# Reordering each engine's per-head schedule in the attention block (PE scores, DVE, ScalarE and GpSimd steps)

A Trainium2 kernel in raw Bass, reviewed for correctness before it was run.

## The reference

~~~python
import numpy as np
import jax
import jax.numpy as jnp
def _softmax(x, axis=-1):
    return jax.nn.softmax(x, axis=axis)
def _gelu(x):
    return jax.nn.gelu(x, approximate=True)
def _silu(x):
    return jax.nn.silu(x)
def _sigmoid(x):
    return jax.nn.sigmoid(x)
def _layernorm(x, axis=-1, eps=1e-05):
    m = jnp.mean(x, axis=axis, keepdims=True)
    v = jnp.var(x, axis=axis, keepdims=True)
    return (x - m) / jnp.sqrt(v + eps)
def _scatter_add(tgt, idx, src, axis=0):
    return tgt.at[idx].add(src)
def _segment_sum(src, seg, n):
    return jax.ops.segment_sum(src, seg, n)
kernel_name = 'mk_adaln_d1_jaxref_r4_e1bc7a'
def setup_inputs(seed: int=0):
    np.random.seed(seed)
    _w = jnp.asarray
    def _L0_attn_setup():
        import jax, jax.numpy as jnp
        import numpy as np
        B, S, HID = (4, 256, 256)
        H, D = (16, 64)
        NEG_INF = -10000000000.0
        def rope_alternate(inputs, position, min_timescale=1.0, max_timescale=10000.0):
            d = inputs.shape[-1]
            half = d // 2
            fraction = 2.0 * jnp.arange(half, dtype=jnp.float32) / d
            timescale = min_timescale * (max_timescale / min_timescale) ** fraction
            sinusoid = position[:, :, None, None] / timescale
            sin, cos = (jnp.sin(sinusoid), jnp.cos(sinusoid))
            first, second = jnp.split(inputs, 2, axis=-1)
            return jnp.concatenate([(first * cos - second * sin).astype(inputs.dtype), (second * cos + first * sin).astype(inputs.dtype)], axis=-1)
        key = jax.random.key(seed)
        k1, k2, k3 = jax.random.split(key, 3)
        x = jax.random.normal(k1, (B, S, HID), dtype=jnp.float32)
        wqkv = jax.random.normal(k2, (HID, 3 * H * D), dtype=jnp.float32) * (1.0 / np.sqrt(HID))
        wo = jax.random.normal(k3, (H * D, HID), dtype=jnp.float32) * (1.0 / np.sqrt(H * D))
        return {'x': x, 'wqkv': wqkv, 'wo': wo}
    _L0_attn_in = _L0_attn_setup()
    def _L0_ffn_setup():
        import jax, jax.numpy as jnp
        import numpy as np
        NUM_EXPERTS = 8
        HIDDEN = 256
        FFN = 1024
        BATCH = 2
        SEQ = 512
        key = jax.random.key(seed)
        k_x, k_g, k_u, k_d = jax.random.split(key, 4)
        scale_in = 1.0 / np.sqrt(HIDDEN)
        scale_mid = 1.0 / np.sqrt(FFN)
        return {'hidden_states': jax.random.normal(k_x, (BATCH, SEQ, HIDDEN), dtype=jnp.float32), 'Wg': jax.random.normal(k_g, (NUM_EXPERTS, HIDDEN, FFN), dtype=jnp.float32) * scale_in, 'Wu': jax.random.normal(k_u, (NUM_EXPERTS, HIDDEN, FFN), dtype=jnp.float32) * scale_in, 'Wd': jax.random.normal(k_d, (NUM_EXPERTS, FFN, HIDDEN), dtype=jnp.float32) * scale_mid}
    _L0_ffn_in = _L0_ffn_setup()
    _L0_c = _w((lambda *s: np.random.randn(*s).astype(np.float32) * 0.05)(8, 256))
    _L0_wmod = _w((lambda *s: np.random.randn(*s).astype(np.float32) * 0.05)(256, 6 * 256) * 256 ** (-0.5))
    _d = {'L0_attn_x': _L0_attn_in['x'], 'L0_attn_wqkv': _L0_attn_in['wqkv'], 'L0_attn_wo': _L0_attn_in['wo'], 'L0_ffn_Wg': _L0_ffn_in['Wg'], 'L0_ffn_Wu': _L0_ffn_in['Wu'], 'L0_ffn_Wd': _L0_ffn_in['Wd'], 'L0_c': _L0_c, 'L0_wmod': _L0_wmod}
    _x0 = _d['L0_attn_x']
    _d['L0_attn_x'] = jax.random.normal(jax.random.fold_in(jax.random.key(seed), 1), (8, 512, 256), dtype=_x0.dtype)
    del _x0
    return _d
def reference(L0_attn_x, L0_attn_wqkv, L0_attn_wo, L0_ffn_Wg, L0_ffn_Wu, L0_ffn_Wd, L0_c, L0_wmod):
    def _L0_attn_ref(x, wqkv, wo):
        import jax, jax.numpy as jnp
        import numpy as np
        B, S, HID = (4, 256, 256)
        H, D = (16, 64)
        NEG_INF = -10000000000.0
        def rope_alternate(inputs, position, min_timescale=1.0, max_timescale=10000.0):
            d = inputs.shape[-1]
            half = d // 2
            fraction = 2.0 * jnp.arange(half, dtype=jnp.float32) / d
            timescale = min_timescale * (max_timescale / min_timescale) ** fraction
            sinusoid = position[:, :, None, None] / timescale
            sin, cos = (jnp.sin(sinusoid), jnp.cos(sinusoid))
            first, second = jnp.split(inputs, 2, axis=-1)
            return jnp.concatenate([(first * cos - second * sin).astype(inputs.dtype), (second * cos + first * sin).astype(inputs.dtype)], axis=-1)
        b, s, _ = x.shape
        qkv = jnp.einsum('bsh,hf->bsf', x, wqkv).reshape(b, s, 3, H, D)
        q, k, v = (qkv[:, :, 0], qkv[:, :, 1], qkv[:, :, 2])
        pos = jnp.broadcast_to(jnp.arange(s, dtype=jnp.float32)[None, :], (b, s))
        q = rope_alternate(q, pos)
        k = rope_alternate(k, pos)
        q = q / jnp.sqrt(jnp.float32(D)).astype(q.dtype)
        logits = jnp.einsum('bqhd,bkhd->bhqk', q, k)
        causal = jnp.where(jnp.tril(jnp.ones((s, s), dtype=bool))[None, None], 0.0, NEG_INF).astype(logits.dtype)
        probs = jax.nn.softmax(logits + causal, axis=-1)
        ctx = jnp.einsum('bhqk,bkhd->bqhd', probs, v).reshape(b, s, H * D)
        return jnp.einsum('bsf,fh->bsh', ctx, wo)
    def _L0_ffn_ref(hidden_states, Wg, Wu, Wd):
        import jax, jax.numpy as jnp
        import numpy as np
        NUM_EXPERTS = 8
        HIDDEN = 256
        FFN = 1024
        BATCH = 2
        SEQ = 512
        B, S, H = hidden_states.shape
        x = hidden_states.reshape(-1, H)
        def expert_step(acc, w):
            wg, wu, wd = w
            h = jax.nn.silu(x @ wg) * (x @ wu)
            return (acc + h @ wd, None)
        acc, _ = jax.lax.scan(expert_step, jnp.zeros_like(x), (Wg, Wu, Wd))
        return acc.reshape(B, S, H)
    x = L0_attn_x
    mod = (_silu(L0_c) @ L0_wmod).reshape(L0_c.shape[0], 6, 1, -1)
    sa, ca, ga, sb, cb, gb = (mod[:, 0], mod[:, 1], mod[:, 2], mod[:, 3], mod[:, 4], mod[:, 5])
    ga = (2 * (ga >= 0) - 1) * jnp.maximum(jnp.abs(ga), 0.25)
    gb = (2 * (gb >= 0) - 1) * jnp.maximum(jnp.abs(gb), 0.25)
    h = _layernorm(x, axis=-1) * (1 + ca) + sa
    x = x + ga * _L0_attn_ref(h, L0_attn_wqkv, L0_attn_wo)
    h = _layernorm(x, axis=-1) * (1 + cb) + sb
    x = x + gb * _L0_ffn_ref(h, L0_ffn_Wg, L0_ffn_Wu, L0_ffn_Wd)
    return x
_drawn_inputs = setup_inputs
def setup_inputs(seed=0):
    import zlib
    import numpy as np
    out = dict(_drawn_inputs(seed))
    spreads = {}
    factors = {}
    for name, (base, spread) in spreads.items():
        noise = np.random.default_rng([zlib.crc32(name.encode()), seed]).standard_normal(out[name].shape)
        drawn = base * np.exp(spread * noise) if base else spread * noise
        out[name] = jnp.asarray(drawn.astype(out[name].dtype))
    for name, factor in factors.items():
        out[name] = (out[name] * factor).astype(out[name].dtype)
    return out
~~~

## The kernel before

This version passed the check below.

Parts that the change does not touch are left out, as marked.

~~~python
import concourse.bass as bass
from concourse import mybir
from contextlib import ExitStack
F32 = mybir.dt.float32
F16 = mybir.dt.float16
I32 = mybir.dt.int32
ACT = mybir.ActivationFunctionType
ALU = mybir.AluOpType
AX = mybir.AxisListType
P = 128
B = 8
S = 512
C = 256
H = 16
D = 64
E = 8
F = 1024
KC = C // P
TT = S // P
G = 4
HG = H // G
CC = H * D // P
FC = F // P
EPS = 1e-5
TINY = 1e-30
EXPONENT = 0x7F800000
H_SCALE = 2.0 ** 13
W_SCALE = 2.0 ** 9
O_SCALE = 2.0 ** 14
QK_SHIFT = 2.0 ** -17
V_SHIFT = 2.0 ** -13
MAX_UNIT = 2.0 ** 15
LOGIT_SCALE = (1.0 / 8.0) / (H_SCALE * W_SCALE * QK_SHIFT) ** 2
ATTN_UNSCALE = 1.0 / (H_SCALE * W_SCALE * V_SHIFT * O_SCALE)
SILU_UNSCALE = 1.0 / (H_SCALE * W_SCALE)
MID_SHIFT = 2.0 ** -19
DOWN_UNSCALE = 1.0 / (H_SCALE * W_SCALE * MID_SHIFT * O_SCALE)
LOG_EXP_SET = 6
WOFF = [0, 512, 896, 1152]
PW = 1280
MASKED = -2.0 ** 15
def flat(ap):
    return ap.rearrange("p a n -> p (a n)")
def three_passes(nc, out, stationary, moving, first, last):
    s, m = stationary, moving
    nc.tensor.matmul(out, s[0], m[0], start=first, stop=False)
    nc.tensor.matmul(out, s[0], m[1], start=False, stop=False)
    return nc.tensor.matmul(out, s[1], m[0], start=False, stop=last)
# ... lines 49 to 58 left out
def adaln_block_kernel(nc, x, wqkv, wo, wg, wu, wd, cT, wmod, cosT, sinT, out, x1_dram, rows_dram):
    ctx = ExitStack()
    with ctx:
        def sb(stack, name, shape, dt=F32):
            return stack.enter_context(nc.sbuf_tensor(name, shape, dt))
        def sem(stack, name):
            return stack.enter_context(nc.semaphore(name))
        bank = [ctx.enter_context(nc.psum_tensor(f"bank{i}", [P, 512], F32)) for i in range(8)]
# ... lines 67 to 84 left out
        wqkv_lo = sb(attn, "wqkv_lo", [P, KC, G, 6 * P], F16)
        wo_hi = sb(attn, "wo_hi", [P, CC, C], F16)
        wo_lo = sb(attn, "wo_lo", [P, CC, C], F16)
        gate_rows = sb(attn, "gate_rows", [P, B, C])
        cos_t = sb(attn, "cos_t", [P, S])
# ... lines 90 to 94 left out
        with ExitStack() as st:
# ... lines 96 to 98 left out
            wqkv_f = sb(st, "wqkv_f", [P, KC * G * 6 * P])
            wo_f = sb(st, "wo_f", [P, CC * C])
            wmod_f = sb(st, "wmod_f", [P, KC, 6 * C])
            c_f = sb(st, "c_f", [P, KC, B])
# ... lines 103 to 272 left out
        with ExitStack() as st:
# ... lines 274 to 288 left out
            ctx32 = sb(st, "ctx32", [P, S])
            ctx_hi = sb(st, "ctx_hi", [P, 2, CC, S], F16)
            ctx_lo = sb(st, "ctx_lo", [P, 2, CC, S], F16)
            x1_t = sb(st, "x1_t", [P, TT, C])
            stats = sb(st, "stats_b", [P, TT, 6])
            names = """pair_full pair_free rope_mul rope_sum rope_hi rope_lo q_stacked k_stacked v_ready v_hi_done v_lo_done
                s_full max_done diag_done st_full exp_done mask_done phi_done plo_done pv_full recip_done ctx_done
                ctx_part ctx_split x_loaded gated x1_done x1_stored bn_done2 agg_done var_done2 rstd_done2 xhat_done2
                h32_done2 hhi_done2 hlo_done2 log_done""".split()
            (pair_full, pair_free, rope_mul, rope_sum, rope_hi, rope_lo, q_stacked, k_stacked, v_ready, v_hi_done, v_lo_done,
             s_full, max_done, diag_done, st_full, exp_done, mask_done, phi_done, plo_done, pv_full, recip_done, ctx_done,
             ctx_part, ctx_split, x_loaded, gated, x1_done, x1_stored, bn_done, agg_done, var_done, rstd_done, xhat_done,
             h32_done, hhi_done, hlo_done, log_done) = (sem(st, n) for n in names)
            rows_out = (sem(st, "q_rows_out"), sem(st, "k_rows_out"))
            Q, K, V = 0, 1, 2
            AHEAD = 5
            STACK = 4 * 16
            pair = (bank[6], bank[7])
            def ready(eng, s, n):
                if not isinstance(n, int) or n > 0:
                    eng.wait_ge(s, n)
            def turn(b, h):
                if isinstance(b, int) and b == 0:
                    return AHEAD + h - h // HG
                return AHEAD + 12 + 15 * (b - 1) + h
# ... lines 314 to 320 left out
            with nc.Block() as block:
                @block.sync
                def _(sp):
                    x_v = x.rearrange("(n p) c -> p n c", p=P)
                    x1_v = x1_dram.rearrange("(n p) c -> p n c", p=P)
                    def stack(b, n, what):
# ... lines 327 to 329 left out
                        sp.wait_ge(rows_out[what], 16 * (G * b + n) + 16)
                        ready(sp, st_full, 3 * (H * b + HG * (n - 1)))
                        for quad in range(4):
                            half = rows_dram[what, quad % 2].rearrange("(i d) l t -> d i l t", i=HG)
# ... lines 334 to 336 left out
                            else:
                                sp.dma_start(k_stack[to, n % 2], half[:, :, quad // 2]).then_inc(k_stacked, 16)
                    def batch(b, first):
                        stack(b, 1, K)
                        stack(b, 2, Q)
                        stack(b, 2, K)
                        stack(b, 3, Q)
                        stack(b, 3, K)
                        if not first:
                            sp.wait_ge(x1_done, 2 * b)
                            sp.dma_start(x1_v[:, bass.ds((b - 1) * TT, TT), :], x1_t[:]).then_inc(x1_stored, 16)
                        stack(b, 4, Q)
                        if not first:
                            sp.wait_ge(x1_stored, 16 * b)
                            sp.wait_ge(xhat_done, b)
# ... lines 352 to 365 left out
                def _(pe):
                    def proj(b, n, what, t):
                        ready(pe, pair_free, t)
                        b, g = ((b + 1) % B, n - G) if n >= G else (b, n)
                        if what in (Q, K):
# ... lines 371 to 377 left out
                            for tt in range(TT):
                                for k in range(KC):
                                    rows = slice(tt * P, (tt + 1) * P)
                                    h = (flat(hT_hi[:, bass.ds(b, 1), k, rows]), flat(hT_lo[:, bass.ds(b, 1), k, rows]))
                                    w = (wqkv_hi[:, k, g, 4 * P:], wqkv_lo[:, k, g, 4 * P:])
                                    last = three_passes(nc, pair[tt // 2][:, (tt % 2) * C:(tt % 2 + 1) * C], h, w,
                                                        k == 0, k == KC - 1)
                        last.then_inc(pair_full, 1)
                    def scores_qk(b, h, qt):
                        par, i = (h // HG) % 2, h % HG
                        if i == 0 and qt == 0:
                            pe.wait_ge(q_stacked, STACK * (G * b + h // HG + 1))
                            pe.wait_ge(k_stacked, STACK * (G * b + h // HG + 1))
                        ready(pe, max_done, TT * (H * b + h) + qt - 1)
                        nc.tensor.matmul(bank[qt % 2][:, 0:(qt + 1) * P], q_stack[:, par, i, 0, qt * P:(qt + 1) * P],
                                         k_stack[:, par, i, 0:(qt + 1) * P], start=True, stop=False)
                        nc.tensor.matmul(bank[qt % 2][:, qt * P:(qt + 1) * P], ident_unit[:], max_mask[:],
                                         start=False, stop=True).then_inc(s_full, 1)
                    def scores_kq(b, h, kt):
                        par, i = (h // HG) % 2, h % HG
                        hh = H * b + h
                        at = 2 * P if kt == 3 else 0
                        to = bank[2 + min(kt, 2)][:, at:at + S - kt * P]
                        rows = slice(kt * P, (kt + 1) * P)
                        if kt < 3:
                            ready(pe, exp_done, 3 * (hh - 1) + kt + 1)
                        if kt == 0:
                            pe.wait_ge(diag_done, hh + 1)
                        nc.tensor.matmul(to, k_stack[:, par, i, rows], q_stack[:, par, i, 0, kt * P:], start=True, stop=False)
                        nc.tensor.matmul(to, k_stack[:, par, i, rows], q_stack[:, par, i, 1, kt * P:], start=False, stop=False)
                        last = nc.tensor.matmul(to, ones15[:], neg_max[:, h % 2, kt * P:], start=False, stop=True)
                        if kt != 2:
                            last.then_inc(st_full, 1)
                    def context(b, h):
                        par, i = (h // HG) % 2, h % HG
                        hh = H * b + h
                        pe.wait_ge(plo_done, hh + 1)
                        if i == 0:
                            pe.wait_ge(v_lo_done, G * b + h // HG + 1)
                        ready(pe, ctx_done, hh)
                        for kt in range(TT):
                            cols = slice(WOFF[kt], WOFF[kt] + S - kt * P)
                            v = (v_hi[:, par, kt * HG + i, :], v_lo[:, par, kt * HG + i, :])
                            last = three_passes(nc, bank[5][:, kt * P:], v, (p_hi[:, h % 2, cols], p_lo[:, h % 2, cols]),
                                                kt == 0, kt == TT - 1)
                        last.then_inc(pv_full, 1)
                    def output(b, half, t):
                        pe.wait_ge(pair_free, t)
                        if half == 0:
                            pe.wait_ge(ctx_split, CC * b + CC)
                        for tt in (2 * half, 2 * half + 1):
                            for c in range(CC):
                                rows = slice(tt * P, (tt + 1) * P)
                                c_part = (flat(ctx_hi[:, bass.ds(b % 2, 1), c, rows]), flat(ctx_lo[:, bass.ds(b % 2, 1), c, rows]))
                                last = three_passes(nc, pair[half][:, (tt % 2) * C:(tt % 2 + 1) * C], c_part,
                                                    (wo_hi[:, c, :], wo_lo[:, c, :]), c == 0, c == CC - 1)
                        last.then_inc(pair_full, 1)
                    def transposes(b, t):
                        pe.wait_ge(xhat_done, b + 1)
                        pe.wait_ge(pair_free, t)
                        for k in range(KC):
                            for tt in range(TT):
                                last = nc.tensor.transpose(pair[k][:, tt * P:(tt + 1) * P], xhat[:, tt, k * P:(k + 1) * P], ident32[:])
                        last.then_inc(pair_full, 1)
                    def batch(b, first):
                        for h in range(H):
                            g = h // HG
                            if not first or h >= 2:
                                context(b, h - 2)
                            scores_qk(b, h + 1, 0)
                            scores_qk(b, h + 1, 1)
                            scores_kq(b, h, 0)
                            scores_qk(b, h + 1, 2)
                            scores_kq(b, h, 1)
                            scores_qk(b, h + 1, 3)
                            scores_kq(b, h, 2)
                            scores_kq(b, h, 3)
                            if h % HG < 3:
                                n, what = ((g + 1, V), (g + 2, Q), (g + 2, K))[h % HG]
                                proj(b, n, what, turn(b, h))
                            elif not first and g < 2:
                                output(b - 1, g, turn(b, h))
                            elif not first and g == 2:
                                transposes(b - 1, turn(b, h))
                    for t, (n, what) in enumerate(((0, Q), (0, K), (1, Q), (1, K), (0, V))):
                        proj(0, n, what, t)
                    for qt in range(TT):
                        scores_qk(0, 0, qt)
                    batch(0, True)
                    with pe.Fori(1, B) as b:
                        batch(b, False)
                    context(B, -2)
                    context(B, -1)
                    for half in range(2):
                        output(B - 1, half, turn(B, half))
                    transposes(B - 1, turn(B, 2))
                @block.vector
                def _(dve):
                    def maxima(b, h):
                        hh = H * b + h
                        for qt in range(TT):
                            dve.wait_ge(s_full, TT * hh + qt + 1)
                            nc.vector.tensor_reduce(row_max[:, h % 2, qt:qt + 1], bank[qt % 2][:, 0:(qt + 1) * P], AX.X,
                                                    ALU.max).then_inc(max_done, 1)
                        dve.wait_ge(max_done, TT * hh + TT)
                        for qt in range(TT):
                            last = nc.vector.tensor_scalar(neg_max[:, h % 2, qt * P:(qt + 1) * P], ident16[:],
                                                           row_max[:, h % 2, qt:qt + 1], -1.0 / MAX_UNIT, ALU.mult, ALU.mult)
                        last.then_inc(diag_done, 1)
                    def release_pair():
                        nc.vector.tensor_copy(spare[:, 0:2], ident16[:, 0:2]).then_inc(pair_free, 1)
                    def rotate(b, n, what, t):
                        r = rope_no(b, n, what)
                        dve.wait_ge(pair_full, t + 1)
                        ready(dve, rope_sum, r)
                        nc.vector.tensor_tensor(rot_part[:, 0, :], pair[0][:], cos_t[:], ALU.mult)
                        nc.vector.tensor_tensor(rot_part[:, 3, :], pair[0][:], sin_t[:], ALU.mult)
                        nc.vector.tensor_tensor(rot_part[:, 1, :], pair[1][:], sin_t[:], ALU.mult)
                        nc.vector.tensor_tensor(rot_part[:, 2, :], pair[1][:], cos_t[:], ALU.mult).then_inc(rope_mul, 1)
                        dve.wait_ge(rope_mul, r + 1)
                        release_pair()
                    def rotated_lo(b, n, what):
                        dve.wait_ge(rope_hi, rope_no(b, n, what) + 1)
                        nc.vector.tensor_tensor(qk_split[:, what, :, 1, :], rot[:], qk_split[:, what, :, 0, :],
                                                ALU.subtract).then_inc(rope_lo, 1)
                    def values_lo(b, n):
                        dve.wait_ge(v_hi_done, G * b + n + 1)
                        for half in range(2):
                            for eo in range(2):
                                to, of = (value_part(v, n % 2, half, eo) for v in (v_lo, v_hi))
                                last = nc.vector.scalar_tensor_tensor(to, value_source(half, eo), V_SHIFT, of, ALU.mult, ALU.subtract)
                        last.then_inc(v_lo_done, 1)
                        dve.wait_ge(v_lo_done, G * b + n + 1)
                        release_pair()
                    def finish_context(b, h):
                        hh = H * b + h
                        mine = slice(0, D) if h % 2 == 0 else slice(D, P)
                        dve.wait_ge(recip_done, hh + 1)
                        nc.vector.tensor_tensor(ctx32[mine, :], bank[5][mine, :], recip[mine, :], ALU.mult).then_inc(ctx_done, 1)
                        if h % 2 == 1:
                            of, c = (b, h // 2) if h >= 0 else (b - 1, h // 2 + CC)
                            hi, lo = (flat(z[:, bass.ds(of % 2, 1), c, :]) for z in (ctx_hi, ctx_lo))
                            n = CC * b + h // 2 + 1
                            dve.wait_ge(ctx_done, hh + 1)
                            nc.vector.tensor_copy(hi, ctx32[:]).then_inc(ctx_part, 1)
                            dve.wait_ge(ctx_part, n)
                            nc.vector.tensor_tensor(lo, ctx32[:], hi, ALU.subtract).then_inc(ctx_split, 1)
                    def residual(b, half, t):
                        tiles = slice(2 * half, 2 * half + 2)
                        scaled = flat(xhat[:, tiles, :])
                        dve.wait_ge(pair_full, t + 1)
                        if half == 0:
                            dve.wait_ge(x_loaded, 16 * b + 16)
                        for j in range(2):
                            last = nc.vector.tensor_tensor(xhat[:, 2 * half + j, :], pair[half][:, j * C:(j + 1) * C],
                                                           flat(gate_rows[:, bass.ds(b, 1), :]), ALU.mult)
                        last.then_inc(gated, 1)
                        dve.wait_ge(gated, 2 * b + half + 1)
                        nc.vector.tensor_tensor(flat(x1_t[:, tiles, :]), scaled, flat(x1_t[:, tiles, :]), ALU.add).then_inc(x1_done, 1)
                        release_pair()
                        dve.wait_ge(x1_done, 2 * b + half + 1)
                        for tt in (2 * half, 2 * half + 1):
                            last = nc.vector.bn_stats(stats[:, tt, :], x1_t[:, tt, :])
                        last.then_inc(bn_done, 1)
                    def statistics(b):
                        dve.wait_ge(v_ready, 2)
                        dve.wait_ge(bn_done, 2 * b + 2)
                        for tt in range(TT):
                            last = nc.vector.bn_aggr(mean_var[:, tt, :], stats[:, tt, :])
                        last.then_inc(agg_done, 1)
                        dve.wait_ge(agg_done, b + 1)
                        nc.vector.tensor_scalar(var_eps[:, 0:TT], mean_var[:, 0:TT, 1], EPS, None, ALU.add).then_inc(var_done, 1)
                    def normalise(b):
                        dve.wait_ge(rstd_done, b + 1)
                        for tt in range(TT):
                            last = nc.vector.tensor_scalar(xhat[:, tt, :], x1_t[:, tt, :], mean_var[:, tt, 0:1], rstd[:, tt:tt + 1],
                                                           ALU.subtract, ALU.mult)
                        last.then_inc(xhat_done, 1)
                    def modulate(b, t, rotations):
                        dve.wait_ge(pair_full, t + 1)
                        dve.wait_ge(rope_sum, rotations)
                        for k in range(KC):
                            normalise_chunk(nc, dve, norm_tiles, pair[k][:], 1, b, k, b * KC + k, h32_done, hhi_done, hlo_done)
                        release_pair()
                    def batch(b, first):
                        for h in range(H):
                            g = h // HG
                            maxima(b, h + 1)
                            if not first or h >= 2:
                                finish_context(b, h - 2)
                            if h % HG == 0:
                                rotated_lo(b, g + 1, K)
                                if not first and g in (1, 2):
                                    residual(b - 1, g - 1, turn(b, h - 1))
                                if not first and g == 3:
                                    modulate(b - 1, turn(b, h - 1), rope_no(b, g + 1, K) + 1)
                            elif h % HG == 1:
                                values_lo(b, g + 1)
                                if not first and g == 2:
                                    statistics(b - 1)
                            elif h % HG == 2:
                                rotate(b, g + 2, Q, turn(b, h - 1))
                                if not first and g == 2:
                                    normalise(b - 1)
                            else:
                                rotated_lo(b, g + 2, Q)
                                rotate(b, g + 2, K, turn(b, h - 1))
                    for t, (n, what) in enumerate(((0, Q), (0, K), (1, Q))):
                        rotate(0, n, what, t)
                        rotated_lo(0, n, what)
                    rotate(0, 1, K, 3)
                    dve.wait_ge(v_ready, 2)
                    values_lo(0, 0)
                    maxima(0, 0)
                    batch(0, True)
                    with dve.Fori(1, B) as b:
                        batch(b, False)
                    finish_context(B, -2)
                    finish_context(B, -1)
                    for half in range(2):
                        residual(B - 1, half, turn(B, half))
                    statistics(B - 1)
                    normalise(B - 1)
                    modulate(B - 1, turn(B, 2), rope_no(B, 1, K) + 1)
                @block.scalar
                def _(act):
                    def exponents(b, h):
                        hh = H * b + h
                        ready(act, plo_done, hh - 1)
                        for j, (bk, w, to) in enumerate(((2, 512, 0), (3, 384, 512), (4, 384, 896))):
                            act.wait_ge(st_full, 3 * hh + j + 1)
                            nc.scalar.activation(p32[:, h % 2, to:to + w], bank[bk][:, 0:w], ACT.Exp,
                                                 scale=logit_scale[:]).then_inc(exp_done, 1)
                    def probs_hi(b, h):
                        hh = H * b + h
                        act.wait_ge(mask_done, hh + 1)
                        ready(act, pv_full, hh - 1)
                        nc.scalar.activation(p_hi[:, h % 2, :], p32[:, h % 2, :], ACT.Copy).then_inc(phi_done, 1)
                    def reciprocals(b, h):
                        hh = H * b + h
                        mine, sums = (slice(0, D), slice(D, P)) if h % 2 == 0 else (slice(D, P), slice(0, D))
                        act.wait_ge(pv_full, hh + 1)
                        ready(act, ctx_done, hh - 1)
                        nc.scalar.activation(recip[mine, :], bank[5][sums, :], ACT.Ln).then_inc(log_done, 1)
                        act.wait_ge(log_done, hh + 1)
                        nc.scalar.activation(recip[mine, :], recip[mine, :], ACT.Exp, scale=-1.0).then_inc(recip_done, 1)
                    def rotated_hi(b, n, what):
                        act.wait_ge(rope_sum, rope_no(b, n, what) + 1)
                        ready(act, q_stacked if what == Q else k_stacked, STACK * (G * b + n))
                        nc.scalar.activation(qk_split[:, what, :, 0, :], rot[:], ACT.Copy).then_inc(rope_hi, 1)
                    def values_hi(b, n, t):
                        act.wait_ge(pair_full, t + 1)
                        ready(act, pv_full, H * b + HG * (n - 1))
                        for half in range(2):
                            for eo in range(2):
                                last = nc.scalar.activation(value_part(v_hi, n % 2, half, eo), value_source(half, eo), ACT.Copy,
                                                            scale=V_SHIFT)
                        last.then_inc(v_hi_done, 1)
                    def batch(b, first):
                        for h in range(H):
                            g = h // HG
                            if not first or h >= 1:
                                probs_hi(b, h - 1)
                            if h % HG == 1:
                                values_hi(b, g + 1, turn(b, h - 1))
                            elif h % HG == 3:
                                rotated_hi(b, g + 2, Q)
                            elif h % HG == 0:
                                rotated_hi(b, g + 1, K)
                            if not first or h >= 2:
                                reciprocals(b, h - 2)
                            exponents(b, h)
                    nc.scalar.add_instruction(mybir.InstLoadActFuncSet(name=nc.get_next_instruction_name(), act_func_set_id=LOG_EXP_SET,
                                                                       engine=mybir.EngineType.Activation))
                    for n, what in ((0, Q), (0, K), (1, Q)):
                        rotated_hi(0, n, what)
                    act.wait_ge(v_ready, 2)
                    values_hi(0, 0, 4)
                    batch(0, True)
                    with act.Fori(1, B) as b:
                        batch(b, False)
                    probs_hi(B, -1)
                    reciprocals(B, -2)
                    reciprocals(B, -1)
                @block.gpsimd
                def _(pool):
                    def mask(b, h):
                        hh = H * b + h
                        pool.wait_ge(exp_done, 3 * hh + 3)
                        nc.gpsimd.tensor_tensor(spare[:, 2:4], ident16[:, 0:2], ident16[:, 0:2], ALU.add)
                        for kt in range(TT):
                            part = p32[:, h % 2, WOFF[kt]:WOFF[kt] + P]
                            last = nc.gpsimd.affine_select(out=part, in_=part, pattern=[[1, P]], compare_op=ALU.is_ge, fill=0.0,
                                                           base=0, channel_multiplier=-1)
                        last.then_inc(mask_done, 1)
                    def probs_lo(b, h):
                        hh = H * b + h
                        pool.wait_ge(phi_done, hh + 1)
                        nc.gpsimd.tensor_tensor(p_lo[:, h % 2, :], p32[:, h % 2, :], p_hi[:, h % 2, :], ALU.subtract).then_inc(plo_done, 1)
                    def rotate_sum(b, n, what):
                        r = rope_no(b, n, what)
                        pool.wait_ge(rope_mul, r + 1)
                        ready(pool, rope_lo, r)
                        nc.gpsimd.tensor_tensor(rot[:, 0, :], rot_part[:, 0, :], rot_part[:, 1, :], ALU.subtract)
                        nc.gpsimd.tensor_tensor(rot[:, 1, :], rot_part[:, 2, :], rot_part[:, 3, :], ALU.add).then_inc(rope_sum, 1)
                    def batch(b, first):
                        for h in range(H):
                            g = h // HG
                            if not first or h >= 1:
                                probs_lo(b, h - 1)
                            mask(b, h)
                            if h % HG == 2:
                                rotate_sum(b, g + 2, Q)
                            elif h % HG == 3:
                                rotate_sum(b, g + 2, K)
                            if not first and h == 9:
                                pool.wait_ge(var_done, b)
                                nc.gpsimd.tensor_tensor(rstd[:, 0:TT], var_eps[:, 0:TT], neg_half[:, 0:TT], ALU.pow).then_inc(rstd_done, 1)
                    nc.gpsimd.memset(v_hi[:], 1.0).then_inc(v_ready, 1)
                    nc.gpsimd.memset(v_lo[:], 0.0).then_inc(v_ready, 1)
                    for n, what in ((0, Q), (0, K), (1, Q), (1, K)):
                        rotate_sum(0, n, what)
                    batch(0, True)
                    with pool.Fori(1, B) as b:
                        batch(b, False)
                    probs_lo(B, -1)
                    pool.wait_ge(var_done, B)
                    nc.gpsimd.tensor_tensor(rstd[:, 0:TT], var_eps[:, 0:TT], neg_half[:, 0:TT], ALU.pow).then_inc(rstd_done, 1)
        attn.close()
        with ExitStack() as st:
            MC = KC * F
            acc = sb(st, "acc", [P, KC, B, S])
            w_f = sb(st, "w_f", [P, 3, MC])
            w_hi = sb(st, "w_hi", [P, 2, 3, MC], F16)
            w_lo = sb(st, "w_lo", [P, 2, 3, MC], F16)
            silu_t = sb(st, "silu_t", [P, 2, S])
            mid32 = sb(st, "mid32", [P, 2, S])
            mid_hi = sb(st, "mid_hi", [P, 2, S], F16)
            mid_lo = sb(st, "mid_lo", [P, 2, S], F16)
            w_amax = sb(st, "w_amax", [P, 4])
            w_amax_all = sb(st, "w_amax_all", [P, 4])
            w_bound = sb(st, "w_bound", [P, 1])
            w_pow2 = sb(st, "w_pow2", [P, 2, 3])
            w_ipow2 = sb(st, "w_ipow2", [P, 2, 3])
            w_step = sb(st, "w_step", [P, 3])
            w_alpha = sb(st, "w_alpha", [P, 1])
            g_unscale = sb(st, "g_unscale", [P, 2])
            mid_scale = sb(st, "mid_scale", [P, 2])
            pgud = sb(st, "pgud", [P, 1])
            down_unscale = sb(st, "down_unscale", [P, 2])
            spare = sb(st, "spare_e", [P, 2])
            yT = sb(st, "yT", [P, 2, KC, S])
            x1_b = sb(st, "x1_b", [P, 2, TT, C])
            names = """w_in acc_zero const_done amax_done amax_reduced bound_done pow_done ipow_done alpha_done w_hi_done
                w_scaled w_split scal_a scal_b scal_done g_full u_full silu_done mid_done mhi_done mlo_done y_full y_free
                yT_done tr_full res_done x1_in0 x1_in1 stored0 stored1""".split()
            (w_in, acc_zero, const_done, amax_done, amax_reduced, bound_done, pow_done, ipow_done, alpha_done, w_hi_done,
             w_scaled, w_split, scal_a, scal_b, scal_done, g_full, u_full, silu_done, mid_done, mhi_done, mlo_done, y_full, y_free,
             yT_done, tr_full, res_done, x1_in0, x1_in1, stored0, stored1) = (sem(st, "e_" + n) for n in names)
            x1_in, stored = (x1_in0, x1_in1), (stored0, stored1)
            g_bank, u_bank, y_bank = bank[0:2], bank[2:4], (bank[4:6], bank[6:8])
            PIECE = MC // 4
            def chunk_no(e, t, j):
                return (e * B + t) * FC + j
            with nc.Block() as block:
                @block.sync
                def _(sp):
                    wg_v = wg.rearrange("e (k p) n -> e p k n", p=P)
                    wu_v = wu.rearrange("e (k p) n -> e p k n", p=P)
                    wd_v = wd.rearrange("e (k p) n -> e p k n", p=P)
                    x1_v = x1_dram.rearrange("(n p) c -> p n c", p=P)
                    out_v = out.rearrange("(n p) c -> p n c", p=P)
                    def load(e):
                        for i, w in enumerate((wg_v, wu_v, wd_v)):
                            src = w[bass.ds(e, 1)].rearrange("e p k n -> (e p) k n")
                            sp.dma_start(w_f[:, i, :].rearrange("p (k n) -> p k n", k=src.shape[1]), src).then_inc(w_in, 16)
                    def load_x1(t, a):
                        sp.dma_start(x1_b[:, a], x1_v[:, bass.ds(t * TT, TT), :]).then_inc(x1_in[a], 16)
                    load(0)
                    sp.wait_ge(w_split, 3)
                    load(1)
                    for a in range(2):
                        load_x1(a, a)
                    with sp.Fori(0, E // 2) as ep:
                        for p in range(2):
                            sp.wait_ge(w_split, (2 * ep + p) * 3 + 6)
                            load((2 * ep + p + 2) % E)
# ... lines 765 to 986 left out
def rotary_tables():
# ... lines 988 to 992 left out
    return [np.ascontiguousarray(np.tile(f(angle).astype(np.float32) * np.float32(QK_SHIFT), (HG, 1))) for f in (np.cos, np.sin)]
def kernel(L0_attn_x, L0_attn_wqkv, L0_attn_wo, L0_ffn_Wg, L0_ffn_Wu, L0_ffn_Wd, L0_c, L0_wmod):
# ... lines 995 to 1014 left out
    args = [nc.dram_tensor(n, a.shape, mybir.dt.from_np(a.dtype), kind="ExternalInput").ap() for n, a in arrays.items()]
    args.append(nc.dram_tensor("out", (B * S, C), F32, kind="ExternalOutput").ap())
    args.append(nc.dram_tensor("x1", (B * S, C), F32, kind="Internal").ap())
    args.append(nc.dram_tensor("rows", (2, 2, P, 2, S), F16, kind="Internal").ap())
# ... lines 1019 to 1022 left out
~~~

## The change

The change re-times the per-head software pipeline of the attention phase. PE issues the four transposed score tiles of head h together, between the first and second pair of row-max score tiles of head h+1. DVE takes the projection-dependent work (rotations, values, residual, modulation) and ScalarE its values at the start of a trip, and GpSimd takes its rotation sums before the mask, so the `pair` banks are released earlier. The rotated high halves are produced right after their sums, with one more in the prologue, and `finish_context` gains a wait on `ctx_split` to keep reuse of `ctx32` ordered.

~~~diff
--- before.py
+++ after.py
@@ -445,14 +445,12 @@
                             if not first or h >= 2:
                                 context(b, h - 2)
                             scores_qk(b, h + 1, 0)
                             scores_qk(b, h + 1, 1)
-                            scores_kq(b, h, 0)
+                            for kt in range(TT):
+                                scores_kq(b, h, kt)
                             scores_qk(b, h + 1, 2)
-                            scores_kq(b, h, 1)
                             scores_qk(b, h + 1, 3)
-                            scores_kq(b, h, 2)
-                            scores_kq(b, h, 3)
                             if h % HG < 3:
                                 n, what = ((g + 1, V), (g + 2, Q), (g + 2, K))[h % HG]
                                 proj(b, n, what, turn(b, h))
                             elif not first and g < 2:
@@ -511,8 +509,10 @@
                         release_pair()
                     def finish_context(b, h):
                         hh = H * b + h
                         mine = slice(0, D) if h % 2 == 0 else slice(D, P)
+                        if h % 2 == 0:
+                            ready(dve, ctx_split, CC * b + h // 2)
                         dve.wait_ge(recip_done, hh + 1)
                         nc.vector.tensor_tensor(ctx32[mine, :], bank[5][mine, :], recip[mine, :], ALU.mult).then_inc(ctx_done, 1)
                         if h % 2 == 1:
                             of, c = (b, h // 2) if h >= 0 else (b - 1, h // 2 + CC)
@@ -561,28 +561,29 @@
                         release_pair()
                     def batch(b, first):
                         for h in range(H):
                             g = h // HG
-                            maxima(b, h + 1)
-                            if not first or h >= 2:
-                                finish_context(b, h - 2)
                             if h % HG == 0:
-                                rotated_lo(b, g + 1, K)
                                 if not first and g in (1, 2):
                                     residual(b - 1, g - 1, turn(b, h - 1))
                                 if not first and g == 3:
                                     modulate(b - 1, turn(b, h - 1), rope_no(b, g + 1, K) + 1)
                             elif h % HG == 1:
                                 values_lo(b, g + 1)
-                                if not first and g == 2:
-                                    statistics(b - 1)
                             elif h % HG == 2:
                                 rotate(b, g + 2, Q, turn(b, h - 1))
-                                if not first and g == 2:
-                                    normalise(b - 1)
                             else:
+                                rotate(b, g + 2, K, turn(b, h - 1))
                                 rotated_lo(b, g + 2, Q)
-                                rotate(b, g + 2, K, turn(b, h - 1))
+                            maxima(b, h + 1)
+                            if not first or h >= 2:
+                                finish_context(b, h - 2)
+                            if h % HG == 0:
+                                rotated_lo(b, g + 1, K)
+                            if not first and h == 9:
+                                statistics(b - 1)
+                            if not first and h == 10:
+                                normalise(b - 1)
                     for t, (n, what) in enumerate(((0, Q), (0, K), (1, Q))):
                         rotate(0, n, what, t)
                         rotated_lo(0, n, what)
                     rotate(0, 1, K, 3)
@@ -635,22 +636,22 @@
                         last.then_inc(v_hi_done, 1)
                     def batch(b, first):
                         for h in range(H):
                             g = h // HG
+                            if h % HG == 1:
+                                values_hi(b, g + 1, turn(b, h - 1))
                             if not first or h >= 1:
                                 probs_hi(b, h - 1)
-                            if h % HG == 1:
-                                values_hi(b, g + 1, turn(b, h - 1))
-                            elif h % HG == 3:
-                                rotated_hi(b, g + 2, Q)
-                            elif h % HG == 0:
-                                rotated_hi(b, g + 1, K)
                             if not first or h >= 2:
                                 reciprocals(b, h - 2)
                             exponents(b, h)
+                            if h % HG == 2:
+                                rotated_hi(b, g + 2, Q)
+                            elif h % HG == 3:
+                                rotated_hi(b, g + 2, K)
                     nc.scalar.add_instruction(mybir.InstLoadActFuncSet(name=nc.get_next_instruction_name(), act_func_set_id=LOG_EXP_SET,
                                                                        engine=mybir.EngineType.Activation))
-                    for n, what in ((0, Q), (0, K), (1, Q)):
+                    for n, what in ((0, Q), (0, K), (1, Q), (1, K)):
                         rotated_hi(0, n, what)
                     act.wait_ge(v_ready, 2)
                     values_hi(0, 0, 4)
                     batch(0, True)
@@ -684,13 +685,13 @@
                         for h in range(H):
                             g = h // HG
                             if not first or h >= 1:
                                 probs_lo(b, h - 1)
-                            mask(b, h)
                             if h % HG == 2:
                                 rotate_sum(b, g + 2, Q)
                             elif h % HG == 3:
                                 rotate_sum(b, g + 2, K)
+                            mask(b, h)
                             if not first and h == 9:
                                 pool.wait_ge(var_done, b)
                                 nc.gpsimd.tensor_tensor(rstd[:, 0:TT], var_eps[:, 0:TT], neg_half[:, 0:TT], ALU.pow).then_inc(rstd_done, 1)
                     nc.gpsimd.memset(v_hi[:], 1.0).then_inc(v_ready, 1)
~~~

## The check

The check is the build for the chip, then a run in the instruction-level simulator with its race detector on. The run must end, and the outputs must be finite and agree with the reference within bounds. The ways it can end:

A. it passes
B. a data race: two accesses to the same memory (SBUF, PSUM or DRAM) that nothing orders, a PSUM bank conflict among them
C. a semaphore race: a wait that different increments can meet, or an increment or clear that is not ordered with a wait and can change what the wait sees
D. deadlock or hang: instructions wait on each other for ever, whether the build finds the cycle, the simulator stops, or the run times out
E. NaN or inf turns up in an output or on the way
F. wrong values: finite, but they differ from the reference by more than the check allows
G. a read of memory that was never written or still holds another tile's data, or an access out of bounds
H. the build refuses the kernel: no space, an operand or instruction that the hardware rules do not allow, or a check of the builder such as low-precision accumulation
I. the chip stops the program with an error

## The review, before the run

**Cyclic waits, PE against DVE and ScalarE.** `scores_qk(b, h + 1, 2)` now sits behind all of `scores_kq(b, h, kt)`.
- Those tiles need `diag_done` of head h, which is DVE trip h-1.
- They also need `exp_done` up to 3*(hh-1)+3, which is ScalarE trip h-1.
- ScalarE trip h-1 needs `mask_done` from Pool trip h-2, and `pv_full` from contexts that PE issues by trip h-1.
- No edge points forward.

**DVE work ahead of `maxima`.**
- `values_lo` at trip 4g+1 needs `values_hi`. That needs the V projection from the end of PE trip 4g and `pv_full` >= H*b+4g, which is `context(4g-1)`, the first step of PE trip 4g+1.
- That context needs `finish_context(4g-2)` from DVE trip 4g and `probs_lo(4g-1)` from Pool trip 4g. Both are earlier.
- `rotate` waits for a projection from the end of the previous PE trip.
- `residual` and `modulate` wait on `turn(b, h - 1)`, also the previous trip.

**Rotation chain.**
- At 4g+3 DVE now runs `rotate(K)` before `rotated_lo(Q)`. `ready(dve, rope_sum, r)` shows that Q's sum has read `rot_part`.
- Pool's K sum waits for `rope_lo` >= r, so `rot` is not overwritten before Q's high and low parts have read it.
- ScalarE's order is 0Q, 0K, 1Q, 1K, then Q at 4g+2 and K at 4g+3. The added prologue entry replaces the old (1,K) at trip 0, so the numbering holds.
- The prologue's 1K needs `k_stacked` >= 64, which is group 0's K stack. That stack is already needed before head 0.
- The extra last high half (b=7, n=5, K) needs 64*33 = 2112. The K stacks number 1+4*8 = 33, which is exactly enough.
- `qk_split` reuse stays guarded by the `q_stacked`/`k_stacked` waits. PE trip 4g+3 already needs the same K stack.

**Pool.** `rotate_sum` before `mask` delays only the mask of that trip. Its reader `probs_hi` runs in the next ScalarE trip. The sum's inputs come from the start of the same DVE trip and from ScalarE work already reached.

**ctx32.** After the reorder, `finish_context(13)` of the last batch is followed directly by `finish_context(B, -2)`. The new wait asks for CC*B-1 = 63. The odd head 13 brings `ctx_split` to 8*7+7 = 63. For b=0, h=0 the count is zero and `ready` skips it.

**PSUM.**
- Banks 0 and 1 are guarded by `max_done`.
- Banks 2 to 4 are guarded by `exp_done`. Tile 3 follows tile 2 in bank 4, and only tile 3 signals.
- Bank 5 is guarded by `ctx_done`.
- Banks 6 and 7 are guarded by `pair_free`; turns run 5..16 in batch 0 and 15 per later batch.
- The Trainium skill's PSUM page says a `first_mm` matmul clears the written-bits of the whole bank over the quadrants it writes. Tile 2's group is finished before tile 3 starts, so this does no harm.

**Other reuse.**
- `neg_max[:, (h+1)%2]` is rewritten after `s_full` of head h+1. That signal follows `scores_kq(h-1)` on PE.
- `p32`, `p_hi`, `p_lo` and `recip` keep their waits.
- `q_stack` is overwritten only after `st_full` of the group two back, whose row-max matmuls were issued earlier.

**Statistics path.** `statistics` ends DVE trip 9, Pool computes `rstd` at the end of its trip 9, `normalise` ends trip 10, and `transposes` wait for `xhat_done` at PE trip 11. Sync's x1 store and reload still wait for `x1_done` and `xhat_done`.

**Least trusted place.** `modulate` now runs before `rotated_lo(b, 4, K)` at trip 12, and `norm_tiles` is defined in omitted lines. Its `dve.wait_ge(rope_sum, rotations)` suggests that the scratch shares memory with the rotation tiles. If it is `rot_part`, Pool has finished reading it and all is well. If it is `rot`, the scratch would overwrite data that ScalarE and DVE still have to read. A wait on `rope_sum` is the natural guard for `rot_part`, so the safe reading is likelier.

**Numerics.** The arithmetic is unchanged. The extra fp16 conversion has the magnitude of the other K rotations.

Chances: A 0.80, B 0.09, C 0.01, D 0.05, E 0.01, F 0.02, G 0.01, H 0.01, I 0.00.

Forecast: A

## The result

The version passed the check.

## An earlier try

An earlier version of this change failed with a data race:

~~~text
RaceCondition: Single-core race (core 0)
WRITE(ctx32) without proper synchronization with prior op READ(ctx32) which is DVE instruction #2232, but this WRITE is only synchronized with DVE instructions through #2231.
Prior Instruction I-4809 : DVE TensorTensor out=[dt.float16@ctx_lo_set:R[DVE_tmp_4810][[8192, 128], [1, 512]]] in=[dt.float32@ctx32_set:[[512, 128], [1, 512]], dt.float16@ctx_hi_set:R[DVE_tmp_4804][[8192, 128], [1, 512]]] op=AluOpType.subtract  update:S[ctx_split]++1
Current Instruction I-4815 : DVE TensorTensor wait:S[recip_done]>=127 out=[dt.float32@ctx32_set:[[512, 64], [1, 512]]] in=[dt.float32@bank5_set:[[512, 64], [1, 512]], dt.float32@recip_set:[[512, 64], [1, 512]]] op=AluOpType.mult  update:S[ctx_done]++1
~~~

From that version to this one:

~~~diff
--- before.py
+++ after.py
@@ -504,18 +504,20 @@
                             for eo in range(2):
                                 to, of = (value_part(v, n % 2, half, eo) for v in (v_lo, v_hi))
                                 last = nc.vector.scalar_tensor_tensor(to, value_source(half, eo), V_SHIFT, of, ALU.mult, ALU.subtract)
                         last.then_inc(v_lo_done, 1)
                         dve.wait_ge(v_lo_done, G * b + n + 1)
                         release_pair()
                     def finish_context(b, h):
                         hh = H * b + h
                         mine = slice(0, D) if h % 2 == 0 else slice(D, P)
+                        if h % 2 == 0:
+                            ready(dve, ctx_split, CC * b + h // 2)
                         dve.wait_ge(recip_done, hh + 1)
                         nc.vector.tensor_tensor(ctx32[mine, :], bank[5][mine, :], recip[mine, :], ALU.mult).then_inc(ctx_done, 1)
                         if h % 2 == 1:
                             of, c = (b, h // 2) if h >= 0 else (b - 1, h // 2 + CC)
                             hi, lo = (flat(z[:, bass.ds(of % 2, 1), c, :]) for z in (ctx_hi, ctx_lo))
                             n = CC * b + h // 2 + 1
                             dve.wait_ge(ctx_done, hh + 1)
                             nc.vector.tensor_copy(hi, ctx32[:]).then_inc(ctx_part, 1)
                             dve.wait_ge(ctx_part, n)
~~~

## Which parts matter

Each of these was run through the same check:

- the change without its part at lines 449 to 454 (from `scores_kq(b, h, 0)`) of the kernel before: passed the check
- the change without its part at lines 515 to 515 (from `dve.wait_ge(recip_done, hh + 1)`) of the kernel before: failed with a data race ("RaceCondition: Single-core race (core 0) / WRITE(ctx32) without proper synchronization with prior op READ(ctx32) which is DVE instruction #2232, but this WRITE is only synchronized with DVE instructions through #2231. / Prior Instruction I-4809 : DVE TensorTensor out=[dt.float16@ctx_lo_set:R[DVE_tmp_4810][[8192, 128], [1, 512]]] in=[dt.float32@ctx32_set:[[512, 128], [1, 512]], dt.float16@ctx_hi_set:R[DVE_tmp_4804][[8192, 128], [1, 512]]] op=AluOpType.subtract  update:S[ctx_split]++1")
- the change without its part at lines 565 to 584 (from `maxima(b, h + 1)`) of the kernel before: passed the check

## Why

**What the runs decide.** Leaving out only the wait on `ctx_split` fails with the same race that the earlier try reported. Leaving out only the DVE reorder passes, and so does leaving out only the PE reorder. The kernel before passed without the wait. That the DVE reorder is what makes the wait necessary follows from the code, as read below; no run left out both.

**ctx32, where it broke.** The late write waits for `S[recip_done]>=127`, so hh is 126. That is `finish_context(B, -2)`, in the tail after the loop. The earlier read is the subtract `nc.vector.tensor_tensor(lo, ctx32[:], hi, ALU.subtract)` of head 125, which is `finish_context(7, 13)` in trip h=15.

In the kernel before, that trip went on with `rotated_lo` and `rotate`. `rotate` contains `dve.wait_ge(rope_mul, r + 1)`, a wait by DVE on a later instruction of its own. That wait covered the subtract, although its purpose was to hold back `release_pair()` until the multiplies had read the `pair` banks. After the reorder, `finish_context` is the last step of trip 15 and the tail follows at once.

**Why `recip_done` is not enough.** The reciprocal of head 126 waits for `pv_full` >= 127. That context waited through `ready(pe, ctx_done, hh)` for `ctx_done` >= 126, which is the multiply of head 125. The copy and the subtract come after that multiply. DVE's own wait on `ctx_part` covers the copy. This matches the report, which says the write is synchronized through #2231 while the reader is #2232.

**Why the fix is exact.** `ready(dve, ctx_split, CC * b + h // 2)` gives 64 - 1 = 63 for b=8, h=-2. There is one increment per odd head, and heads 1 to 125 give 63, so the wait covers exactly that subtract. A count one lower would leave it uncovered. A count one higher would make DVE wait for a subtract that it issues itself later. Neither was run.

**Inside the loop.** Between an odd `finish_context` and the next even one stands `maxima`, with `dve.wait_ge(max_done, TT * hh + TT)`. DVE waits there on a later instruction of its own. This fits with the report naming only the tail, though no run gives the wait to the tail alone.

Program order on DVE is not taken as ordering between its compute instructions. The Trainium skill's page on VectorE perf modes likewise says that its pipeline drain does not make a same-engine read-after-write safe.

**PE order.** `scores_qk(b, h + 1, 2)` now comes after all four `scores_kq` of head h. Those wait for `diag_done` of head h, made by `maxima(b, h)` in DVE trip h-1, and for exponents of head h-1, made in ScalarE trip h-1. Every holder precedes its waiter, so no cycle forms.

**Rotations.** In a trip with h % HG equal to 3, DVE runs `rotate(b, g + 2, K, ...)` before `rotated_lo(b, g + 2, Q)`. The first waits with `ready(dve, rope_sum, r)` until Pool has read `rot_part` for Q. Pool's K sum waits with `ready(pool, rope_lo, r)` until Q's low half has read `rot`.

ScalarE's added prologue entry `(1, K)` keeps the sequence of high halves unbroken. Without it, `rope_hi` would be one short at `rotated_lo(0, 1, K)` in DVE trip 0. The next high half, `(2, Q)`, needs a rotation that DVE issues in trip 2, so by the code the kernel would hang. That was not run.

**What is not settled.** The ScalarE and Pool moves were not run separately. `norm_tiles` stands in lines left out, so what orders it around `modulate` cannot be read here; the pass shows that the check found no race there.

## On a chip

The pass leaves open whether a chip would have corrupted `ctx32` without the new wait. The Trainium skill's page on VectorE perf modes measures stale same-engine reads after writes, not a write overtaking an earlier read, and no chip run is shown. Whether the new order is faster is also shown by nothing here.

## The review in hindsight

The forecast was right. The deciding step was the `ctx32` paragraph: it saw that `finish_context(13)` is now directly followed by `finish_context(B, -2)`, and it worked out that the wait for 63 equals the count reached by head 13. The failed runs confirm that an ordering was missing there, and the pass shows that the check found no other.

The review did not say what had ordered the pair before, namely `dve.wait_ge(rope_mul, r + 1)` in `rotate`. Nor did it say why `recip_done` stops at the multiply. With those two steps it could have shown that the wait was necessary as well as sufficient.

The place it trusted least, `modulate` ahead of `rotated_lo(b, 4, K)`, passed the check. It was closed there by likelihood, because the tiles are defined in lines left out.

## What to carry to other kernels

When steps within one engine's loop body are moved, list which self-waits stood between two uses of a buffer, including waits meant for other buffers, and check whether any still stands between them and waits for the earlier use itself or, where that use is a compute instruction, for a compute instruction that the engine issued after it. Do this separately for the join between the last trip and the code after the loop, because that is where the runs without the new wait failed. Then follow the remaining semaphore chain to the exact instruction it covers, since a chain that reaches the multiply does not cover a later read by the same engine.
